# A change to a kernel

A Trainium2 kernel in raw Bass. Each change is traced through the code before it is run; then its result is given, and at the end why.

## The inputs

From the reference program:

~~~python
kernel_name = 'mk_adj_resnorm_d1_adj_r2_33b9d9'
_drawn_inputs = setup_inputs
def setup_inputs(seed: int=0):
    np.random.seed(seed)
    _w = jnp.asarray
    def _rec_inputs():
        import jax
        import jax.numpy as jnp
        _gk = jax.random.key(seed)
        x = -0.0001538 + 1 * jax.random.normal(jax.random.fold_in(_gk, 1), (16, 512, 384), jnp.float32)
        _a = jax.random.bernoulli(jax.random.fold_in(_gk, 2), 0.03125, (16, 512, 512))
        _a = jnp.logical_or(_a, jnp.swapaxes(_a, -1, -2))
        _a = jnp.logical_or(_a, jnp.eye(512, dtype=bool))
        _af = _a.astype(jnp.float32)
        _af = _af * jax.random.uniform(jax.random.fold_in(_gk, 3), (16, 512, 512), jnp.float32, 0.05, 4.42607)
        adj = _af
        return (x, adj)
    x, adj = _rec_inputs()
    def _L0_gnn_setup():
        import jax, jax.numpy as jnp
        import numpy as np
        NUM_HEADS = 12
        HIDDEN = 384
        HEAD = HIDDEN // NUM_HEADS
        SCALE = HIDDEN ** (-0.5)
        key = jax.random.key(seed)
        ks = jax.random.split(key, 8)
        B, N = (16, 256)
        std = HIDDEN ** (-0.5)
        return {'x': jax.random.normal(ks[0], (B, N, HIDDEN), dtype=jnp.float32), 'encoding_bias': jax.random.normal(ks[1], (B, N, N), dtype=jnp.float32), 'Wq': jax.random.normal(ks[2], (HIDDEN, HIDDEN), dtype=jnp.float32) * std, 'Wk': jax.random.normal(ks[3], (HIDDEN, HIDDEN), dtype=jnp.float32) * std, 'Wv': jax.random.normal(ks[4], (HIDDEN, HIDDEN), dtype=jnp.float32) * std, 'bv': jax.random.normal(ks[5], (HIDDEN,), dtype=jnp.float32) * 0.01, 'Wo': jax.random.normal(ks[6], (HIDDEN, HIDDEN), dtype=jnp.float32) * std, 'bo': jax.random.normal(ks[7], (HIDDEN,), dtype=jnp.float32) * 0.01}
    _L0_gnn_all = _L0_gnn_setup()
    _L0_gnn_in = {k: v for k, v in _L0_gnn_all.items() if k in ('Wq', 'Wk', 'Wv', 'bv', 'Wo', 'bo')}
    del _L0_gnn_all
    return {'x': x, 'adj': adj, 'L0_gnn_Wq': _L0_gnn_in['Wq'], 'L0_gnn_Wk': _L0_gnn_in['Wk'], 'L0_gnn_Wv': _L0_gnn_in['Wv'], 'L0_gnn_bv': _L0_gnn_in['bv'], 'L0_gnn_Wo': _L0_gnn_in['Wo'], 'L0_gnn_bo': _L0_gnn_in['bo']}
def setup_inputs(seed=0):
    import zlib
    import numpy as np
    out = dict(_drawn_inputs(seed))
    spreads = {}
    factors = {'L0_gnn_bv': 5.148, 'L0_gnn_bo': 5.682}
    for name, (base, spread) in spreads.items():
        noise = np.random.default_rng([zlib.crc32(name.encode()), seed]).standard_normal(out[name].shape)
        drawn = base * np.exp(spread * noise) if base else spread * noise
        out[name] = jnp.asarray(drawn.astype(out[name].dtype))
    for name, factor in factors.items():
        out[name] = (out[name] * factor).astype(out[name].dtype)
    return out
~~~

## The kernel

This version passes the check below. Parts that the changes do not touch are left out, as marked.

~~~python
from contextlib import ExitStack
import concourse.bass as bass
from concourse import mybir
F32 = mybir.dt.float32
F32R = mybir.dt.float32r
ALU = mybir.AluOpType
ACT = mybir.ActivationFunctionType
AX = mybir.AxisListType
B, N, D = 16, 512, 384
HEADS = 12
HD = D // HEADS
P = 128
SCALE = float(D) ** -0.5
EPS = 1e-5
BIG = 3.0e38
G = D // P
A = P // HD
NT = N // P
HALVES = 2
PER_HALF = NT // HALVES
UNITS = G * HALVES * A * PER_HALF
UNITS_G = UNITS // G
UNITS_H = UNITS_G // HALVES
NHALF = G * HALVES
HN = N // HALVES
BLOCKS = 3
STACK_DMAS = BLOCKS * 2 * A
SLOTS = 3
# ... lines 29 to 47 stand in the diff
    return not (first and rel < 0) and not (last and rel > 0)
def unit(u):
    g, r = divmod(u, UNITS_G)
# ... lines 51 to 71 stand in the diff
        engine.wait_ge(semaphore, count)
def wait_apart(engine, semaphore, count, carried, met):
    count = worked_out(engine, count)
    engine.wait_ge(carried, met)
    engine.wait_ge(semaphore, count)
def worked_out(engine, count):
    return count if isinstance(count, int) else engine.to_reg(count)
def vector_evacs(b, u):
    return b * len(VECTOR_UNITS) + sum(v <= u for v in VECTOR_UNITS) - (
        sum(v > UNITS + u for v in VECTOR_UNITS) if u < 0 else 0)
def scalar_evacs(b, u):
    scalar_units = [v for v in range(UNITS) if v not in VECTOR_UNITS]
    return b * len(scalar_units) + sum(v <= u for v in scalar_units) - (
        sum(v > UNITS + u for v in scalar_units) if u < 0 else 0)
def build(nc, x, adj, wq, wk, wv, bv, wo, bo, out):
    with ExitStack() as ctx:
        def sb(name, shape, dt=F32):
            return ctx.enter_context(nc.sbuf_tensor(name, shape, dt))
        def bank(name):
            return ctx.enter_context(nc.psum_tensor(name, [P, N], F32))
# ... lines 92 to 95 left out
        bv_rows, bo_rows = sb("bv_rows", [P, D]), sb("bo_rows", [P, D])
        w_hi, w_lo = sb("w_hi", [P, 4, G, D], F32R), sb("w_lo", [P, 4, G, D], F32R)
        x_rows = sb("x_rows", [P, NT, D])
        resid = sb("resid", [P, NT, D])
        xt_hi, xt_lo = sb("xt_hi", [P, G, N], F32R), sb("xt_lo", [P, G, N], F32R)
        kt_hi, kt_lo = sb("kt_hi", [P, 2, N], F32R), sb("kt_lo", [P, 2, N], F32R)
        qt_hi, qt_lo = sb("qt_hi", [P, 2, N], F32R), sb("qt_lo", [P, 2, N], F32R)
        k_stack = sb("k_stack", [BLOCKS * HD, G, A, N], F32R)
        q_stack = sb("q_stack", [BLOCKS * HD, G, A, N], F32R)
        adj_rows = sb("adj_rows", [P, NT, N])
        v_rows = sb("v_rows", [P, NT, D])
        neg_a = sb("neg_a", [P, SLOTS, N])
        p_rows = sb("p_rows", [P, SLOTS, N])
        pt = sb("pt", [P, 2, A * NT * HN])
        o_cols = sb("o_cols", [P, N])
        ot_hi, ot_lo = sb("ot_hi", [P, G, N], F32R), sb("ot_lo", [P, G, N], F32R)
        y = sb("y", [P, 2, D])
        neg_max, row_sum = sb("neg_max", [P, UNITS]), sb("row_sum", [P, UNITS])
        k_sum = sb("k_sum", [P, G])
        k_sum_heads = sb("k_sum_heads", [P, P], F32R)
        lin_next, lin = sb("lin_next", [P, UNITS]), sb("lin", [P, UNITS])
        adj_sum = sb("adj_sum", [P, NT])
# ... lines 118 to 120 left out
        recip_heads = sb("recip_heads", [P, UNITS_G, HD])
# ... lines 122 to 125 left out
        o_bank = bank("o_bank")
        chunk_banks = [bank(f"chunk_bank{i}") for i in range(BANKS)]
        w_loaded, bias_loaded, x_loaded, resid_loaded = map(sem, ("w_loaded", "bias_loaded", "x_loaded", "resid_loaded"))
        adj_loaded = [sem(f"adj_loaded{t}") for t in range(NT)]
        stack_loaded = [sem(f"stack_loaded{g}") for g in range(G)]
        stored = [sem(f"stored{i}") for i in range(2)]
        ident_ready, mask_cleared, mask_ready = sem("ident_ready"), sem("mask_cleared"), sem("mask_ready")
        w_turned, w_hi_ready, w_lo_ready = sem("w_turned"), sem("w_hi_ready"), sem("w_lo_ready")
        x_turned, x_hi_ready, x_lo_ready = sem("x_turned"), sem("x_hi_ready"), sem("x_lo_ready")
        kq_done, kq_hi_ready, kq_lo_ready = sem("kq_done"), sem("kq_hi_ready"), sem("kq_lo_ready")
        k_sum_ready, lin_done, lin_read = sem("k_sum_ready"), sem("lin_done"), sem("lin_read")
        v_done, v_ready = sem("v_done"), sem("v_ready")
        scores_done, max_done, exp_done = sem("scores_done"), sem("max_done"), sem("exp_done")
        turned, pt_by_vector, pt_by_scalar = sem("turned"), sem("pt_by_vector"), sem("pt_by_scalar")
        pv_done, adj_summed, lin_moved, stats = sem("pv_done"), sem("adj_summed"), sem("lin_moved"), sem("stats")
        recip_ready, r_done, r_ready = sem("recip_ready"), sem("r_done"), sem("r_ready")
        o_ready, o_hi_ready, o_lo_ready = sem("o_ready"), sem("o_hi_ready"), sem("o_lo_ready")
        norm_scalars = sem("norm_scalars")
        proj_done, norm_step, y_ready, resid_ready = sem("proj_done"), sem("norm_step"), sem("y_ready"), sem("resid_ready")
# ... lines 145 to 154 stand in the diff
                return u, 0
            return (None, 0) if last else (u - UNITS, 1)
        block = ctx.enter_context(nc.Block())
        def bodies(engine, body, last_part):
            body(0, True, False)
            with engine.Fori(1, B - 1) as b:
                body(b, False, False)
            body(B - 1, False, True)
            last_part()
        @block.sync
        def _(sp):
            def load_x(b):
                wait(sp, x_turned, G * b)
                sp.dma_start(x_rows[:, :, :], x[bass.ds(b, 1)].rearrange("o (t p) d -> p (o t) d", p=P)).then_inc(x_loaded, 16)
            def load_adj(b, t):
                sp.dma_start(adj_rows[:, t, :], adj[bass.ds(b, 1), t * P:(t + 1) * P, :].rearrange("o p n -> p (o n)")).then_inc(adj_loaded[t], 16)
            def load_resid(b):
                stores = worked_out(sp, 16 * (NT // 2) * b)
                wait(sp, norm_step, 4 * NT * b)
                for slot in stored:
                    wait(sp, slot, stores)
                sp.dma_start(resid[:, :, :], x[bass.ds(b, 1)].rearrange("o (t p) d -> p (o t) d", p=P)).then_inc(resid_loaded, 16)
            def stack(b, g):
                parts_made = worked_out(sp, 2 * G * b + 2 * g + 2)
                wait(sp, scores_done, UNITS * (b - 1) + UNITS_G * (g + 1))
                sp.wait_ge(kq_lo_ready, parts_made)
                for a in range(A):
                    own = slice(HD * a, HD * a + HD)
                    for to, parts in ((k_stack, (kt_hi, kt_lo, kt_hi)), (q_stack, (qt_hi, qt_hi, qt_lo))):
                        for j, part in enumerate(parts):
                            sp.dma_start(to[HD * j:HD * j + HD, g, a, :].bitcast(F32), part[own, g % 2, :].bitcast(F32)).then_inc(stack_loaded[g], 16)
            def store(b, t):
                sp.wait_ge(y_ready, NT * b + t + 1)
                sp.dma_start(out[bass.ds(b, 1), t * P:(t + 1) * P, :].rearrange("o p d -> p (o d)"), y[:, t % 2, :]).then_inc(stored[t % 2], 16)
            for w, src in enumerate((wq, wk, wv, wo)):
                sp.dma_start(w_rows[:, w, :, :], src.rearrange("(t p) i -> p t i", p=P)).then_inc(w_loaded, 16)
            load_x(0)
            for rows, src in ((bv_rows, bv), (bo_rows, bo)):
                sp.dma_start(rows[:, :], src.rearrange("(o d) -> o d", o=1).broadcast_to([P, D])).then_inc(bias_loaded, 16)
            for t in range(NT):
                load_adj(0, t)
            for g in range(G):
                stack(0, g)
            def body(b, first, last):
                if not last:
                    load_x(b + 1)
                if not first:
                    for t in range(NT):
                        store(b - 1, t)
                load_resid(b)
                if not last:
                    stack(b + 1, 0)
                    stack(b + 1, 1)
                    for half in range(HALVES):
                        sp.wait_ge(max_done, UNITS * b + UNITS - UNITS_H * (HALVES - 1 - half))
                        for n2 in range(PER_HALF):
                            load_adj(b + 1, half * PER_HALF + n2)
                    stack(b + 1, 2)
            def last_part():
                for t in range(NT):
                    store(B - 1, t)
                for slot in stored:
                    sp.wait_ge(slot, 16 * NT // 2 * B)
            bodies(sp, body, last_part)
        @block.gpsimd
        def _(pool):
            nc.gpsimd.memset(ident[:, :], 0.0).then_inc(mask_cleared, 1)
            nc.gpsimd.memset(head_mask[:, :], 0.0).then_inc(mask_cleared, 1)
            nc.gpsimd.memset(minus_half[:, :], -0.5).then_inc(mask_cleared, 1)
            pool.wait_ge(mask_cleared, 3)
# ... lines 225 to 227 left out
            for a in range(A):
                own = slice(HD * a, HD * a + HD)
                if a:
                    pool.wait_ge(mask_ready, a)
                nc.gpsimd.memset(head_mask[own, own], 1.0).then_inc(mask_ready, 1)
            def add_bias(b):
                pool.wait_ge(resid_loaded, 16 * (b + 1))
                nc.gpsimd.tensor_tensor(resid[:, :, :], resid[:, :, :], bo_rows[:, :].unsqueeze(1).broadcast_to([P, NT, D]),
                                        ALU.add).then_inc(resid_ready, 1)
            def spread(b, g):
                wait(pool, r_done, G * b + g)
                wait_apart(pool, stats, 6 * (G * b + g + 1), bias_loaded, 32)
                nc.gpsimd.tensor_copy(recip_heads[:, :, :], recip_live[:, :].unsqueeze(2).broadcast_to([P, UNITS_G, HD])).then_inc(recip_ready, 1)
            def low_part(b, g):
                pool.wait_ge(o_hi_ready, G * b + g + 1)
                nc.gpsimd.tensor_tensor(ot_lo[:, g, :], o_cols[:, :], ot_hi[:, g, :].bitcast(F32), ALU.subtract).then_inc(o_lo_ready, 1)
            def normalise(b, t):
                slot = t % 2
                wait_apart(pool, norm_step, 4 * (NT * b + t + 1), bias_loaded, 32)
                nc.gpsimd.tensor_scalar(neg_mean[:, slot, :], mv[:, slot, 0:1], -1.0, 0.0, ALU.mult, ALU.add).then_inc(norm_scalars, 1)
                nc.gpsimd.tensor_tensor(rstd[:, slot, :], variance[:, slot, :], minus_half[:, :], ALU.pow).then_inc(norm_scalars, 1)
                wait_apart(pool, norm_scalars, 2 * (NT * b + t + 1), bias_loaded, 32)
                nc.gpsimd.tensor_scalar(y[:, slot, :], y[:, slot, :], neg_mean[:, slot, :], rstd[:, slot, :], ALU.add, ALU.mult).then_inc(y_ready, 1)
            pool.wait_ge(mask_ready, A)
            pool.wait_ge(bias_loaded, 32)
            def body(b, first, last):
                if not first:
                    spread(b - 1, 2)
                    low_part(b - 1, 2)
                    for t in range(NT):
                        normalise(b - 1, t)
                add_bias(b)
                for g in range(G - 1):
                    spread(b, g)
                    low_part(b, g)
            def last_part():
                spread(B - 1, 2)
                low_part(B - 1, 2)
                for t in range(NT):
                    normalise(B - 1, t)
            bodies(pool, body, last_part)
        @block.tensor
        def _(pe):
            def turn_w(i, bank):
                w, t = divmod(i, G)
                for s in range(G):
                    last = pe.transpose(bank[:, s * P:(s + 1) * P], w_rows[:, w, s, t * P:(t + 1) * P], ident[:, :])
                last.then_inc(w_turned, 1)
            def turn_x(b, t, bank):
                pe.wait_ge(x_loaded, 16 * (b + 1))
# ... lines 278 to 295 stand in the diff
                for t in range(NT):
                    rows = slice(t * P, (t + 1) * P)
# ... lines 298 to 308 stand in the diff
                    last = pe.transpose(bank[:, t * P:(t + 1) * P], recip_heads[:, t * A:(t + 1) * A, :].rearrange("p a d -> p (a d)"), ident[:, :])
                last.then_inc(r_done, 1)
            def scores(b, u):
                g, half, a, n2, t = unit(u)
                if u % UNITS_G == 0:
                    pe.wait_ge(stack_loaded[g], 16 * STACK_DMAS * (b + 1))
                wait(pe, max_done, UNITS * b + u - 1)
                pe.matmul(score_bank[u % 2][:, :], q_stack[:, g, a, t * P:(t + 1) * P], k_stack[:, g, a, :],
                          start=True, stop=True).then_inc(scores_done, 1)
            def turn_p(b, u):
                pe.wait_ge(exp_done, UNITS * b + u + 1)
                if (u - 2) % UNITS in VECTOR_UNITS:
                    wait(pe, pt_by_vector, vector_evacs(b, u - 2))
                else:
                    wait(pe, pt_by_scalar, scalar_evacs(b, u - 2))
# ... lines 324 to 357 stand in the diff
                if chunk is not None:
                    kind, index, b = chunk
                    pe.wait_ge(*{
                        "w": (w_lo_ready, index + 1),
                        "x": (x_lo_ready, G * b + index + 1),
                        "k": (kq_lo_ready, 2 * G * b + 2 * index + 1),
                        "q": (kq_lo_ready, 2 * G * b + 2 * index + 2),
                        "lin": (lin_read, G * b + index + 1),
                        "v": (v_ready, NT * b + index + 1),
                        "o": (norm_step, 4 * (NT * b + index) + 1),
                        "r": (r_ready, G * b + index + 1),
# ... lines 369 to 379 stand in the diff
                for s in range(UNITS):
# ... lines 381 to 397 stand in the diff
            def exponential(b, u):
                act.wait_ge(max_done, UNITS * b + u + 1)
# ... lines 400 to 406 stand in the diff
                    nc.scalar.activation(w_hi[:, w, t, :], bank[:, 0:D], ACT.Copy, scale=SCALE if w == 0 else 1.0).then_inc(w_hi_ready, 1)
                if kind == "x":
                    act.wait_ge(x_turned, G * b + index + 1)
                    nc.scalar.activation(xt_hi[:, index, :], bank[:, :], ACT.Copy).then_inc(x_hi_ready, 1)
                if kind in ("k", "q"):
                    act.wait_ge(kq_done, 2 * G * b + 2 * index + 1 + (kind == "q"))
                    if kind == "k":
                        wait(act, stack_loaded[{0: 2, 1: 1, 2: 0}[index]], 16 * STACK_DMAS * (b + (index == 2)))
                        nc.scalar.activation(kt_hi[:, index % 2, :], bank[:, :], ACT.Copy, accum_out=k_sum[:, index:index + 1]).then_inc(kq_hi_ready, 1)
                    else:
                        nc.scalar.activation(qt_hi[:, index % 2, :], bank[:, :], ACT.Copy).then_inc(kq_hi_ready, 1)
                if kind == "r":
                    act.wait_ge(r_done, G * b + index + 1)
                    wait(act, o_lo_ready, G * b + index)
                    nc.scalar.activation(o_cols[:, :], bank[:, :], ACT.Copy).then_inc(r_ready, 1)
            def round_o(b, g):
                act.wait_ge(o_ready, G * b + g + 1)
                if g == 0:
                    wait(act, proj_done, NT * b)
                nc.scalar.activation(ot_hi[:, g, :], o_cols[:, :], ACT.Copy).then_inc(o_hi_ready, 1)
            def take_pt(b, u):
                g, half, a, n2, t = unit(u)
                h = g * HALVES + half
                act.wait_ge(turned, UNITS * b + u + 1)
# ... lines 431 to 438 stand in the diff
                for s in range(UNITS):
                    u, rel = ahead(s, AHEAD, last)
                    if u is not None:
# ... lines 442 to 454 stand in the diff
        def _(dve):
            def row_max(b, u):
                g, half, a, n2, t = unit(u)
                if u in (0, 1, UNITS_H, UNITS_H + 1):
                    dve.wait_ge(adj_loaded[t], 16 * (b + 1))
                wait(dve, exp_done, UNITS * b + u + 1 - SLOTS)
                wait_apart(dve, scores_done, UNITS * b + u + 1, adj_loaded[t], 16)
                nc.vector.tensor_tensor_reduce(neg_a[:, u % SLOTS, :], score_bank[u % 2][:, :], adj_rows[:, t, :], -1.0, BIG,
                                               ALU.add, ALU.min, neg_max[:, u:u + 1]).then_inc(max_done, 1)
            def chunk(b, kind, index, bank):
                if kind == "w":
                    w, t = divmod(index, G)
                    dve.wait_ge(w_hi_ready, index + 1)
                    nc.vector.scalar_tensor_tensor(w_lo[:, w, t, :], bank[:, 0:D], SCALE if w == 0 else 1.0,
                                                   w_hi[:, w, t, :].bitcast(F32), ALU.mult, ALU.subtract).then_inc(w_lo_ready, 1)
                if kind == "x":
                    dve.wait_ge(x_hi_ready, G * b + index + 1)
                    nc.vector.tensor_tensor(xt_lo[:, index, :], bank[:, :], xt_hi[:, index, :].bitcast(F32), ALU.subtract).then_inc(x_lo_ready, 1)
                if kind in ("k", "q"):
# ... lines 474 to 479 stand in the diff
                    dve.wait_ge(lin_done, G * b + index + 1)
                    of_heads = bank[:, :].rearrange("p (h n a d) -> p h a n d", h=HALVES, n=PER_HALF, a=A)[:, :, :, :, 0]
                    nc.vector.tensor_copy(lin_next[:, index * UNITS_G:(index + 1) * UNITS_G].rearrange("p (h a n) -> p h a n", h=HALVES, a=A),
                                          of_heads).then_inc(lin_read, 1)
                if kind == "v":
                    dve.wait_ge(v_done, NT * b + index + 1)
                    nc.vector.tensor_tensor(v_rows[:, index, :], bank[:, 0:D], bv_rows[:, :], ALU.add).then_inc(v_ready, 1)
                if kind == "o":
                    residual_norm(b, index, bank)
            def residual_norm(b, t, bank):
                done = 4 * (NT * b + t)
                slot = t % 2
                dve.wait_ge(proj_done, NT * b + t + 1)
                dve.wait_ge(resid_ready, b + 1)
                if t >= 2:
                    dve.wait_ge(stored[slot], 16 * (NT // 2 * b + t // 2))
                nc.vector.tensor_tensor(y[:, slot, :], bank[:, 0:D], resid[:, t, :], ALU.add).then_inc(norm_step, 1)
                dve.wait_ge(norm_step, done + 1)
                nc.vector.bn_stats(bn[:, slot, :], y[:, slot, :]).then_inc(norm_step, 1)
                wait_apart(dve, norm_step, done + 2, norm_step, 1)
                nc.vector.bn_aggr(mv[:, slot, :], bn[:, slot, :]).then_inc(norm_step, 1)
                dve.wait_ge(norm_step, done + 3)
                nc.vector.tensor_scalar(variance[:, slot, :], mv[:, slot, 1:2], EPS, None, ALU.add).then_inc(norm_step, 1)
            def sum_adj(b, half):
                nc.vector.tensor_reduce(adj_sum[:, half * PER_HALF:(half + 1) * PER_HALF],
                                        adj_rows[:, half * PER_HALF:(half + 1) * PER_HALF, :], AX.X, ALU.add).then_inc(adj_summed, 1)
            def move_lin(b):
                dve.wait_ge(lin_read, G * (b + 1))
                nc.vector.tensor_copy(lin[:, :], lin_next[:, :]).then_inc(lin_moved, 1)
            def reciprocals(b, g):
                cols = slice(g * UNITS_G, (g + 1) * UNITS_G)
                done = 6 * (G * b + g)
                def heads(ap):
                    return ap.rearrange("p (h a n) -> p h a n", h=HALVES, a=A)
                dve.wait_ge(exp_done, UNITS * b + (g + 1) * UNITS_G)
                dve.wait_ge(lin_moved, b + 1)
                dve.wait_ge(adj_summed, HALVES * (b + 1))
                nc.vector.tensor_tensor(heads(a_sum[:, :]), heads(lin[:, cols]),
                                        adj_sum[:, :].rearrange("p (h n) -> p h n", h=HALVES).unsqueeze(2).broadcast_to([P, HALVES, A, PER_HALF]),
# ... lines 519 to 521 left out
                dve.wait_ge(stats, done + 2)
                nc.vector.scalar_tensor_tensor(live[:, :], a_sum[:, :], 0.0, max_zero[:, :], ALU.is_equal, ALU.mult).then_inc(stats, 1)
                dve.wait_ge(stats, done + 4)
                nc.vector.tensor_scalar(live[:, :], live[:, :], -1.0, 1.0, ALU.mult, ALU.add).then_inc(stats, 1)
                dve.wait_ge(stats, done + 5)
                wait(dve, recip_ready, G * b + g)
                nc.vector.tensor_tensor(recip_live[:, :].rearrange("p (h n a) -> p h a n", h=HALVES, a=A), heads(recip[:, :]),
                                        heads(live[:, :]), ALU.mult).then_inc(stats, 1)
            def divide_o(b, g):
                dve.wait_ge(r_ready, G * b + g + 1)
                dve.wait_ge(pv_done, NHALF * b + (g + 1) * HALVES)
                nc.vector.tensor_tensor(o_cols[:, :], o_bank[:, :], o_cols[:, :], ALU.mult).then_inc(o_ready, 1)
            def take_pt(b, u):
                g, half, a, n2, t = unit(u)
                h = g * HALVES + half
                dve.wait_ge(turned, UNITS * b + u + 1)
                wait(dve, pv_done, NHALF * b + h - 1)
                nc.vector.tensor_copy(pt_tile(h)[:, a, :, n2 * P:(n2 + 1) * P],
# ... lines 540 to 547 stand in the diff
                for s in range(UNITS):
                    u, rel = ahead(s, AHEAD, last)
                    if u is not None:
                        row_max(b + rel, u)
                    if s == 0:
                        move_lin(b)
                    if s in ADJ_SUM_STEP:
# ... lines 555 to 572 stand in the diff
    import numpy as np
    import concourse.bacc as bacc
    from concourse.bass_utils import run_bass_kernel_spmd
    nc = bacc.Bacc("TRN2", target_bir_lowering=False, num_devices=1)
    given = {"x": x, "adj": adj, "wq": L0_gnn_Wq, "wk": L0_gnn_Wk, "wv": L0_gnn_Wv, "bv": L0_gnn_bv,
             "wo": L0_gnn_Wo, "bo": L0_gnn_bo}
    arrays = {name: np.ascontiguousarray(a) for name, a in given.items()}
    args = [nc.dram_tensor(name, a.shape, mybir.dt.from_np(a.dtype), kind="ExternalInput").ap() for name, a in arrays.items()]
    shape, dtype = OUTPUT
    out = nc.dram_tensor("out", shape, mybir.dt.from_np(np.dtype(dtype)), kind="ExternalOutput").ap()
    build(nc, *args, out)
    return run_bass_kernel_spmd(nc, [arrays], core_ids=[0]).results[0]["out"]
~~~

## The check

Each version is built for the chip and then run in the instruction-level simulator with its race detector on. The run must end, and the outputs must be finite and agree with the reference within bounds. A version can fail by a data race, a semaphore race, a deadlock, NaN or inf, wrong values, a read of memory that it has not written, or a refusal by the build. The simulator fills memory that was never written with NaN and refuses most reads of bytes that still belong to an earlier tile. The race detector takes semaphore waits and drains, with what follows from them, as order. Queue order serves between TensorE's matmuls and transposes, except in the row-tile case below; on another engine it does not order a compute instruction's write after an earlier compute instruction's read, whatever the distance. It also counts as data races, when nothing orders them, two engines on one PSUM bank and 32-partition quadrant, reads included; two matmuls from different row tiles of one tiling mode into one bank and quadrant; and two Pool instructions in which different Q7 cores both read or both write the same 16 partitions, the cores being counted from each operand's start partition. A wait on an engine's compute instruction covers its earlier compute instructions. Most reads of SBUF or PSUM bytes last written under another tensor's name are refused, padding included.

## Change 1, to the kernel above

~~~diff
--- before.py
+++ after.py
@@ -29,19 +29,21 @@
 SCORES_AHEAD = 3
 AHEAD = 2
 CHUNKS = [
-    (3, "r", 2, -1), (3, "v", 0, 0), (4, "v", 1, 0), (5, "v", 2, 0), (6, "v", 3, 0),
-    (8, "o", 0, -1), (10, "o", 1, -1), (11, "o", 2, -1), (12, "o", 3, -1),
-    (13, "x", 0, 1), (14, "x", 1, 1), (15, "x", 2, 1),
-    (18, "k", 0, 1), (19, "r", 0, 0), (20, "q", 0, 1), (22, "lin", 0, 1),
-    (23, "k", 1, 1), (26, "q", 1, 1), (28, "lin", 1, 1),
-    (34, "k", 2, 1), (35, "r", 1, 0), (37, "q", 2, 1), (39, "lin", 2, 1),
+    ((1, 2, 3), "v", 0, 0, 0), ((4,), "r", 2, -1, 2), ((4, 5, 6), "v", 1, 0, 1), ((6, 7, 8), "v", 2, 0, 0), ((8, 9, 10), "v", 3, 0, 1),
+    ((10,), "x", 0, 1, 2), ((11,), "x", 1, 1, 2), ((13,), "x", 2, 1, 2),
+    ((15, 16, 17), "k", 0, 1, 0), ((18, 19, 20), "q", 0, 1, 1), ((20,), "r", 0, 0, 2),
+    ((21, 22, 23), "o", 0, -1, 0), ((23,), "lin", 0, 1, 2), ((24, 25, 26), "o", 1, -1, 1), ((27, 28, 29), "o", 2, -1, 0),
+    ((30, 31, 32), "o", 3, -1, 1), ((33, 34, 35), "k", 1, 1, 0), ((36,), "r", 1, 0, 2), ((36, 37, 38), "q", 1, 1, 1),
+    ((39, 40, 41), "k", 2, 1, 0), ((40,), "lin", 1, 1, 2), ((42, 43, 44), "q", 2, 1, 1), ((46,), "lin", 2, 1, 2),
 ]
 VECTOR_READS_AFTER = 1
 BANKS = 3
-FIRST_CHUNKS = [("w", i) for i in range(4 * G)] + [("x", t) for t in range(G)] + [
-    (kind, g) for g in range(G) for kind in ("k", "q", "lin")]
-LAST_CHUNKS = [("r", 2)] + [("o", t) for t in range(NT)]
-PV_STEP = {8 * h + 9: (h, 0) for h in range(NHALF - 1)} | {1: (NHALF - 1, -1)}
+FIRST_CHUNKS = [(kind, index, i % BANKS) for i, (kind, index) in enumerate(
+    [("w", i) for i in range(4 * G)] + [("x", t) for t in range(G)] + [(kind, g) for g in range(G) for kind in ("k", "q", "lin")])]
+LAST_CHUNKS = [("r", 2, 2)] + [("o", t, t % 2) for t in range(NT)]
+PV_STEP = {(UNITS_H * h + 10 + m) % UNITS: (h, m, -((UNITS_H * h + 10 + m) // UNITS)) for h in range(NHALF) for m in range(NT)}
+ROUND_STEP = [33, 39, 7]
+DIVIDE_STEP = [22, 38, 6]
 ADJ_SUM_STEP = [4, 8]
 VECTOR_UNITS = [u for u in range(UNITS) if u % 3 == 1]
 def present(rel, first, last):
@@ -51,21 +53,17 @@
     half, r = divmod(r, UNITS_H)
     a, n2 = divmod(r, PER_HALF)
     return g, half, a, n2, half * PER_HALF + n2
-def chunk_bank(i):
-    return i % BANKS
-def before_in_bank(i, b, first, last):
-    for j in range(i - 1, -1, -1):
-        if chunk_bank(j) == chunk_bank(i) and present(CHUNKS[j][3], first, last):
-            return CHUNKS[j][1], CHUNKS[j][2], b + CHUNKS[j][3]
+def before_in_bank(bank, upto, b, first, last):
+    for steps, kind, index, rel, own in reversed(CHUNKS[:upto]):
+        if own == bank and present(rel, first, last):
+            return kind, index, b + rel
     if first:
-        return before_in_list(FIRST_CHUNKS, len(FIRST_CHUNKS), i, 0)
-    for j in range(len(CHUNKS) - 1, -1, -1):
-        if chunk_bank(j) == chunk_bank(i):
-            return CHUNKS[j][1], CHUNKS[j][2], b - 1 + CHUNKS[j][3]
-def before_in_list(chunks, upto, i, b):
-    for j in range(upto - 1, -1, -1):
-        if chunk_bank(j) == chunk_bank(i):
-            return *chunks[j], b
+        return before_in_list(FIRST_CHUNKS, len(FIRST_CHUNKS), bank, 0)
+    return [(kind, index, b - 1 + rel) for steps, kind, index, rel, own in CHUNKS if own == bank][-1]
+def before_in_list(chunks, upto, bank, b):
+    for kind, index, own in reversed(chunks[:upto]):
+        if own == bank:
+            return kind, index, b
     return None
 def wait(engine, semaphore, count):
     if not (isinstance(count, int) and count <= 0):
@@ -145,10 +143,10 @@
         def pt_tile(h):
             return pt[:, h % 2, :].rearrange("p (a m n) -> p a m n", a=A, m=NT)
         w_rows = pt[:, :, :].rearrange("p b f -> p (b f)")[:, 0:4 * G * D].rearrange("p (w t i) -> p w t i", w=4, t=G)
-        def body_chunks(step, first, last):
-            for i, (at, kind, index, rel) in enumerate(CHUNKS):
-                if at == step and present(rel, first, last):
-                    yield i, kind, index, rel
+        def done_chunks(step, first, last):
+            for steps, kind, index, rel, bank in CHUNKS:
+                if steps[-1] == step and present(rel, first, last):
+                    yield kind, index, rel, chunk_banks[bank]
         def ahead(step, lead, last):
             u = step + lead
             if u < UNITS:
@@ -278,18 +276,20 @@
                 for s in range(NT):
                     last = pe.transpose(bank[:, s * P:(s + 1) * P], x_rows[:, s, t * P:(t + 1) * P], ident[:, :])
                 last.then_inc(x_turned, 1)
-            def three_products(dst, pairs, done):
+            def three_products(dst, pairs, done, piece):
                 for n, (lhs, rhs) in enumerate(pairs):
-                    last = pe.matmul(dst, lhs, rhs, start=(n == 0), stop=(n == len(pairs) - 1))
-                last.then_inc(done, 1)
+                    if piece in (None, n * G // len(pairs)):
+                        last = pe.matmul(dst, lhs, rhs, start=(n == 0), stop=(n == len(pairs) - 1))
+                if piece in (None, G - 1):
+                    last.then_inc(done, 1)
             def parts(left, left_cols, right, right_cols):
                 return [(left[i][:, t, left_cols], right[j][:, t, right_cols])
                         for t in range(G) for i, j in ((0, 0), (0, 1), (1, 0))]
             def weight(w):
                 return (w_hi[:, w], w_lo[:, w])
-            def project_kq(b, w, g, bank):
+            def project_kq(b, w, g, bank, piece):
                 pe.wait_ge(x_lo_ready, G * (b + 1))
-                three_products(bank[:, :], parts(weight(w), slice(g * P, (g + 1) * P), (xt_hi, xt_lo), slice(0, N)), kq_done)
+                three_products(bank[:, :], parts(weight(w), slice(g * P, (g + 1) * P), (xt_hi, xt_lo), slice(0, N)), kq_done, piece)
             def linear_sums(b, g, bank):
                 pe.wait_ge(k_sum_ready, G * b + g + 1)
                 pe.wait_ge(kq_lo_ready, 2 * G * b + 2 * g + 2)
@@ -298,11 +298,11 @@
                     for n, part in enumerate((qt_hi, qt_lo)):
                         last = pe.matmul(bank[:, rows], part[:, g % 2, rows], k_sum_heads[:, :], start=(n == 0), stop=(n == 1))
                 last.then_inc(lin_done, 1)
-            def project_v(b, t, bank):
-                three_products(bank[:, 0:D], parts((xt_hi, xt_lo), slice(t * P, (t + 1) * P), weight(2), slice(0, D)), v_done)
-            def project_out(b, t, bank):
+            def project_v(b, t, bank, piece):
+                three_products(bank[:, 0:D], parts((xt_hi, xt_lo), slice(t * P, (t + 1) * P), weight(2), slice(0, D)), v_done, piece)
+            def project_out(b, t, bank, piece):
                 pe.wait_ge(o_lo_ready, G * (b + 1))
-                three_products(bank[:, 0:D], parts((ot_hi, ot_lo), slice(t * P, (t + 1) * P), weight(3), slice(0, D)), proj_done)
+                three_products(bank[:, 0:D], parts((ot_hi, ot_lo), slice(t * P, (t + 1) * P), weight(3), slice(0, D)), proj_done, piece)
             def turn_recip(b, g, bank):
                 pe.wait_ge(recip_ready, G * b + g + 1)
                 for t in range(NT):
@@ -324,34 +324,34 @@
                 for m in range(NT):
                     last = pe.transpose(turn_bank[u % 2][:, m * P:(m + 1) * P], p_rows[:, u % SLOTS, m * P:(m + 1) * P], ident[:, :])
                 last.then_inc(turned, 1)
-            def weigh_v(b, h):
+            def weigh_v(b, h, m):
                 g, half = divmod(h, HALVES)
-                if half == 0:
-                    wait(pe, o_ready, G * b + g)
                 if h == 0:
-                    pe.wait_ge(v_ready, NT * (b + 1))
-                pe.wait_ge(pt_by_vector, vector_evacs(b, UNITS_H * (h + 1) - 1))
-                pe.wait_ge(pt_by_scalar, scalar_evacs(b, UNITS_H * (h + 1) - 1))
-                tile = pt_tile(h)
-                for m in range(NT):
-                    for a in range(A):
-                        head = g * P + a * HD
-                        last = pe.matmul(o_bank[a * HD:(a + 1) * HD, half * HN:(half + 1) * HN], v_rows[:, m, head:head + HD],
-                                         tile[:, a, m, :], start=(m == 0), stop=(m == NT - 1), tile_position=(0, a * HD))
-                last.then_inc(pv_done, 1)
-            def chunk(b, kind, index, bank):
+                    pe.wait_ge(v_ready, NT * b + m + 1)
+                if m == 0:
+                    if half == 0:
+                        wait(pe, o_ready, G * b + g)
+                    pe.wait_ge(pt_by_vector, vector_evacs(b, UNITS_H * (h + 1) - 1))
+                    pe.wait_ge(pt_by_scalar, scalar_evacs(b, UNITS_H * (h + 1) - 1))
+                for a in range(A):
+                    head = g * P + a * HD
+                    last = pe.matmul(o_bank[a * HD:(a + 1) * HD, half * HN:(half + 1) * HN], v_rows[:, m, head:head + HD],
+                                     pt_tile(h)[:, a, m, :], start=(m == 0), stop=(m == NT - 1), tile_position=(0, a * HD))
+                if m == NT - 1:
+                    last.then_inc(pv_done, 1)
+            def chunk(b, kind, index, bank, piece=None):
                 if kind == "w":
                     turn_w(index, bank)
                 if kind == "x":
                     turn_x(b, index, bank)
                 if kind in ("k", "q"):
-                    project_kq(b, int(kind == "k"), index, bank)
+                    project_kq(b, int(kind == "k"), index, bank, piece)
                 if kind == "lin":
                     linear_sums(b, index, bank)
                 if kind == "v":
-                    project_v(b, index, bank)
+                    project_v(b, index, bank, piece)
                 if kind == "o":
-                    project_out(b, index, bank)
+                    project_out(b, index, bank, piece)
                 if kind == "r":
                     turn_recip(b, index, bank)
             def bank_free(chunk):
@@ -369,11 +369,11 @@
                     }[kind])
             pe.wait_ge(ident_ready, 1)
             pe.wait_ge(w_loaded, 64)
-            for i, (kind, index) in enumerate(FIRST_CHUNKS):
-                bank_free(before_in_list(FIRST_CHUNKS, i, i, 0))
+            for i, (kind, index, bank) in enumerate(FIRST_CHUNKS):
+                bank_free(before_in_list(FIRST_CHUNKS, i, bank, 0))
                 if kind == "k" and index == 0:
                     pe.wait_ge(w_lo_ready, 4 * G)
-                chunk(0, kind, index, chunk_banks[chunk_bank(i)])
+                chunk(0, kind, index, chunk_banks[bank])
             for u in range(SCORES_AHEAD):
                 scores(0, u)
             def body(b, first, last):
@@ -381,17 +381,20 @@
                     u, rel = ahead(s, SCORES_AHEAD, last)
                     if u is not None:
                         scores(b + rel, u)
-                    if s in PV_STEP and present(PV_STEP[s][1], first, last):
-                        weigh_v(b + PV_STEP[s][1], PV_STEP[s][0])
+                    if s in PV_STEP and present(PV_STEP[s][2], first, last):
+                        weigh_v(b + PV_STEP[s][2], *PV_STEP[s][0:2])
                     turn_p(b, s)
-                    for i, kind, index, rel in body_chunks(s, first, last):
-                        bank_free(before_in_bank(i, b, first, last))
-                        chunk(b + rel, kind, index, chunk_banks[chunk_bank(i)])
+                    for i, (steps, kind, index, rel, bank) in enumerate(CHUNKS):
+                        if s in steps and present(rel, first, last):
+                            if s == steps[0]:
+                                bank_free(before_in_bank(bank, i, b, first, last))
+                            chunk(b + rel, kind, index, chunk_banks[bank], steps.index(s) if len(steps) > 1 else None)
             def last_part():
-                weigh_v(B - 1, NHALF - 1)
-                for i, (kind, index) in enumerate(LAST_CHUNKS):
-                    bank_free(before_in_list(LAST_CHUNKS, i, i, B - 1) or before_in_bank(len(CHUNKS) + (i - len(CHUNKS)) % BANKS, B - 1, False, True))
-                    chunk(B - 1, kind, index, chunk_banks[chunk_bank(i)])
+                for m in range(NT):
+                    weigh_v(B - 1, NHALF - 1, m)
+                for i, (kind, index, bank) in enumerate(LAST_CHUNKS):
+                    bank_free(before_in_list(LAST_CHUNKS, i, bank, B - 1) or before_in_bank(bank, len(CHUNKS), B - 1, False, True))
+                    chunk(B - 1, kind, index, chunk_banks[bank])
             bodies(pe, body, last_part)
         @block.scalar
         def _(act):
@@ -400,7 +403,7 @@
                 wait(act, turned, UNITS * b + u + 1 - SLOTS)
                 nc.scalar.activation(p_rows[:, u % SLOTS, :], neg_a[:, u % SLOTS, :], ACT.Exp, bias=neg_max[:, u:u + 1],
                                      scale=-1.0, accum_out=row_sum[:, u:u + 1]).then_inc(exp_done, 1)
-            def chunk(b, kind, index, bank, i):
+            def chunk(b, kind, index, bank):
                 if kind == "w":
                     w, t = divmod(index, G)
                     act.wait_ge(w_turned, index + 1)
@@ -431,8 +434,8 @@
                 wait(act, pv_done, NHALF * b + h - 1)
                 nc.scalar.activation(pt_tile(h)[:, a, :, n2 * P:(n2 + 1) * P],
                                      turn_bank[u % 2][:, :].rearrange("p (m n) -> p m n", m=NT), ACT.Copy).then_inc(pt_by_scalar, 1)
-            for i, (kind, index) in enumerate(FIRST_CHUNKS):
-                chunk(0, kind, index, chunk_banks[chunk_bank(i)], i)
+            for kind, index, bank in FIRST_CHUNKS:
+                chunk(0, kind, index, chunk_banks[bank])
             for u in range(AHEAD):
                 exponential(0, u)
             def body(b, first, last):
@@ -442,13 +445,13 @@
                         exponential(b + rel, u)
                     if s not in VECTOR_UNITS:
                         take_pt(b, s)
-                    for i, kind, index, rel in body_chunks(s, first, last):
-                        chunk(b + rel, kind, index, chunk_banks[chunk_bank(i)], i)
-                    for i, kind, index, rel in body_chunks(s - VECTOR_READS_AFTER - 2, first, last):
-                        if kind == "r":
-                            round_o(b + rel, index)
+                    for kind, index, rel, bank in done_chunks(s, first, last):
+                        chunk(b + rel, kind, index, bank)
+                    if s in ROUND_STEP and not (first and s == ROUND_STEP[2]):
+                        g = ROUND_STEP.index(s)
+                        round_o(b - (g == 2), g)
             def last_part():
-                chunk(B - 1, "r", 2, chunk_banks[0], 0)
+                chunk(B - 1, "r", 2, chunk_banks[2])
                 round_o(B - 1, 2)
             bodies(act, body, last_part)
         @block.vector
@@ -474,6 +477,7 @@
                     hi, lo = (kt_hi, kt_lo) if kind == "k" else (qt_hi, qt_lo)
                     dve.wait_ge(kq_hi_ready, 2 * G * b + 2 * index + 1 + (kind == "q"))
                     if kind == "k":
+                        wait(dve, lin_done, G * b + index)
                         nc.vector.tensor_scalar(k_sum_heads[:, :], head_mask[:, :], k_sum[:, index:index + 1], None, ALU.mult).then_inc(k_sum_ready, 1)
                     nc.vector.tensor_tensor(lo[:, index % 2, :], bank[:, :], hi[:, index % 2, :].bitcast(F32), ALU.subtract).then_inc(kq_lo_ready, 1)
                 if kind == "lin":
@@ -540,8 +544,8 @@
                                       turn_bank[u % 2][:, :].rearrange("p (m n) -> p m n", m=NT)).then_inc(pt_by_vector, 1)
             dve.wait_ge(mask_ready, A)
             dve.wait_ge(bias_loaded, 32)
-            for i, (kind, index) in enumerate(FIRST_CHUNKS):
-                chunk(0, kind, index, chunk_banks[chunk_bank(i)])
+            for kind, index, bank in FIRST_CHUNKS:
+                chunk(0, kind, index, chunk_banks[bank])
             for u in range(AHEAD):
                 row_max(0, u)
             def body(b, first, last):
@@ -555,18 +559,18 @@
                         sum_adj(b, ADJ_SUM_STEP.index(s))
                     if s % UNITS_G == UNITS_G - 1:
                         reciprocals(b, s // UNITS_G)
-                    for i, kind, index, rel in body_chunks(s - VECTOR_READS_AFTER, first, last):
-                        chunk(b + rel, kind, index, chunk_banks[chunk_bank(i)])
-                    for i, kind, index, rel in body_chunks(s - VECTOR_READS_AFTER - 1, first, last):
-                        if kind == "r":
-                            divide_o(b + rel, index)
+                    for kind, index, rel, bank in done_chunks(s - VECTOR_READS_AFTER, first, last):
+                        chunk(b + rel, kind, index, bank)
+                    if s in DIVIDE_STEP and not (first and s == DIVIDE_STEP[2]):
+                        g = DIVIDE_STEP.index(s)
+                        divide_o(b - (g == 2), g)
                     if s in VECTOR_UNITS:
                         take_pt(b, s)
             def last_part():
                 divide_o(B - 1, 2)
-                for i, (kind, index) in enumerate(LAST_CHUNKS):
+                for kind, index, bank in LAST_CHUNKS:
                     if kind == "o":
-                        chunk(B - 1, kind, index, chunk_banks[chunk_bank(i)])
+                        chunk(B - 1, kind, index, chunk_banks[bank])
             bodies(dve, body, last_part)
 OUTPUT = ((B, N, D), "float32")
 def kernel(x, adj, L0_gnn_Wq, L0_gnn_Wk, L0_gnn_Wv, L0_gnn_bv, L0_gnn_Wo, L0_gnn_bo):
~~~

### Trace

1. Hunks in order.
- CHUNKS: entries become (steps, kind, index, rel, bank). k, q, v and o are split over three steps, on banks 0 and 1; r, x and lin use bank 2.
- FIRST_CHUNKS and LAST_CHUNKS carry banks. PV_STEP maps a step to (h, m, rel). ROUND_STEP and DIVIDE_STEP are new.
- `before_in_bank` and `before_in_list` search by bank.
- `done_chunks` replaces `body_chunks`, keyed on steps[-1].
- `three_products` takes `piece`; it increments kq_done, v_done or proj_done at the last piece only.
- `weigh_v` handles one m per call, on o_bank, v_rows and pt, with v_ready, o_ready and pv_done.
- The PE body and last part call pieces.
- ACT: `round_o` moves to steps 33, 39, 7 (ot_hi, o_hi_ready).
- DVE: a lin_done wait before k_sum_heads; `divide_o` moves to steps 22, 38, 6.
- No hunk touches the gpsimd block or the sync block.

2. Constants: UNITS=48, UNITS_G=16, UNITS_H=8, NHALF=6, NT=4, G=3. `n * G // len(pairs)` with nine pairs gives n=0..2 piece 0, 3..5 piece 1, 6..8 piece 2. start falls in piece 0, stop and the increment in piece 2. Each product runs once.

3. Can two chunks share a bank while one is unfinished? Bank 0: v0 1-3, v2 6-8, k0 15-17, o0 21-23, o2 27-29, k1 33-35, k2 39-41. Bank 1: v1 4-6, v3 8-10, q0 18-20, o1 24-26, o3 30-32, q1 36-38, q2 42-44. Bank 2: r2 4, x 10, 11, 13, r0 20, lin0 23, r1 36, lin1 40, lin2 46. No spans overlap, and `bank_free` at steps[0] names the preceding one. At b=0, v0 finds k2 in FIRST_CHUNKS (entry 21, bank 0), giving kq_lo_ready >= 5. At b=1 it finds k2 with b-1+1=1, giving 11. These agree with the increments.

4. weigh_v: h=0 runs at steps 10-13, h=1 18-21, h=2 26-29, h=3 34-37, h=4 42-45, h=5 at 2-5 of the next trip. Does h=2 start over o_bank before it is divided? At step 26 it waits o_ready >= 3b+1, from divide_o(b,0) at DVE step 22, which waits pv_done >= 6b+2, posted by h=1, m=3 at step 21. That chain is sound. For g=1, 37 then 38 then 42; for g=2, 5 then 6 then 10.

5. v_rows reuse: DVE writes v_rows[:,0] at step 4 after v_done >= 4b+1, posted by PE at step 3. The previous trip's reader, weigh_v(b-1,5,0), was at PE step 2. v1 is written at DVE step 7, its reader at step 3. The v_done wait covers the earlier PE matmuls. No race.

6. xt_hi: rewritten by ACT at step 10 after x_turned. v3 piece 2 precedes x0 in CHUNKS at PE step 10, so the last reader is covered.

7. k_sum_heads: k2 writes it at DVE step 42 after `wait(dve, lin_done, G * b + index)`; lin1 posts at PE step 40. Available in time. k1 writes at 36, after lin0 at 23.

8. Trip b=0 through the r chain. PE step 20 runs turn_recip(0,0), waiting recip_ready >= 1. Pool's body(0) is add_bias(0), spread(0,0), low_part(0,0), spread(0,1), low_part(0,1). spread(0,0) needs stats 6 from DVE step 15, so recip_ready reaches 1. divide_o at 22 and round_o at 33 let low_part(0,0) run; spread(0,1) follows before PE step 36. ACT's r1 wait, o_lo_ready >= 1, is met. round_o(0,1) at 39 releases low_part(0,1). Body 0 ends with recip_ready = 2 and no "o" chunk issued, since rel=-1 is absent.

9. Trip b=1: does Pool's order still match the moved "o" chunks? Pool's body(1) reads:
`spread(b - 1, 2)`, `low_part(b - 1, 2)`, `for t in range(NT): normalise(b - 1, t)`, `add_bias(b)`, then `spread(b, g)`.
spread(0,2) takes recip_ready to 3. PE step 4 runs turn_recip(0,2) with `>= 3`. ACT's r copy, divide_o(0,2) at DVE step 6 and round_o at ACT step 7 release low_part(0,2). Pool then stands at normalise(0,0), waiting norm_step >= 4*(0+0+1) = 4.

10. Who raises norm_step? Only `residual_norm`, called on DVE for kind "o". For batch 0, index 0, steps[-1]=23, so DVE reaches it at step 24 and waits proj_done >= 1. proj_done is posted by PE at piece 2 of o0, at step 23; pieces start at step 21.

11. PE in trip 1 reaches step 20 first. There ((20,), "r", 0, 0, 2) calls turn_recip(1,0): `pe.wait_ge(recip_ready, G * b + g + 1)` = 4. The fourth increment is spread(1,0). Pool issues that only after normalise(0,0..3) and add_bias(1). normalise(0,0) needs norm_step 4, which needs proj_done 1, which needs PE step 23, behind the wait at step 20.
So PE waits on Pool, Pool on DVE, DVE on PE. The numbers close: recip_ready stuck at 3, norm_step at 0, proj_done at 0.

12. Could anything break the cycle? normalise(0,3) even needs norm_step 16, from o3 at PE steps 30-32. add_bias(1) needs resid_loaded 32, and load_resid(1) waits norm_step >= 16 and the stores of batch 0, which also wait on those steps. No other code posts recip_ready or norm_step, and the omitted Pool lines sit in the setup before the bodies. Before the change, "o" stood at steps 8-12, ahead of r0 at 19, so the same Pool order was satisfied there.

13. Does another fault come earlier? ot_hi: round_o(b,0) at step 33 waits proj_done >= 4b, and o3 ends at 32. kt_hi slot 0 for k2 waits stack_loaded[0]; in body 0 SP has no stores and reaches stack(1,0) after load_resid(0). lin: move_lin at step 0 waits lin_read, whose lin2 increment on DVE follows reciprocals at step 47. Body 0 shows no race.

14. Weighing: the cycle of steps 9 to 11 depends on no timing; every schedule meets it in the first trip of the Fori. No earlier fault was found in the prologue or trip 0. The forecast is a deadlock, with PE held at step 20 of b=1 on recip_ready >= 4.

Verdict before the run: it deadlocks (chance of passing: 2 in 100).

### Result

The version deadlocked.

~~~text
DeadlockException: Deadlock detected!
simulate(): machine quiescent with 17 timeline(s) still parked — deadlock:
  Core 0: PL waits for DVE, DVE waits for PE, PE waits for PL.
  The program has branches, so an instruction said to be still to come may never run.
  Core 0: PL is stuck at I-491 (TensorScalarPtr, kernel.py:245): norm_step (Sem148) is 0 and must be >= 4. DVE I-4895 (TensorTensor, kernel.py:500) would add 1, but comes 17 instructions after I-4866, where DVE is stuck; 47 more instructions would add to i
~~~

## Trying a fix

Step 11 found it: Pool (PL), held with `norm_step` 0 against 4, is in `normalise(0, 0)`; DVE's I-4895 fits `residual_norm`'s first increment. The message is cut before PE's wait. Pool must issue `spread(b, 0)` before normalising, while `low_part(b, 0)` stays after it.

~~~diff
--- before.py
+++ after.py
@@ -253,10 +253,12 @@
                     spread(b - 1, 2)
                     low_part(b - 1, 2)
+                spread(b, 0)
+                if not first:
                     for t in range(NT):
                         normalise(b - 1, t)
                 add_bias(b)
-                for g in range(G - 1):
-                    spread(b, g)
-                    low_part(b, g)
+                low_part(b, 0)
+                spread(b, 1)
+                low_part(b, 1)
             def last_part():
                 spread(B - 1, 2)
~~~

`spread(b, 0)` needs statistics from DVE step 15 and r2 from PE step 4, so r0 passes at step 20 and the o chunks follow. Normalising precedes `low_part(b, 0)`, because DVE step 30 needs a store of y while `round_o(b, 0)` comes at ACT step 33. `r_done` and `recip_ready` still guard the moved buffers. The remaining risk is a race in later trips that the deadlock hid. Chance of passing: 83 in 100.

The patched version passed the check.

The run confirms the new Pool order and shows no race behind the deadlock; the patched version was not run on a chip. The patch cures the fault and adds no wait. `spread(b, 0)` only needs values ready before the first `normalise` can start, so it gives up no part of the change. Another place, moving `((20,), "r", 0, 0, 2)` behind the "o" entries, would also require moving `divide_o` and `weigh_v`.

## Why change 1 failed

Each engine runs its stream in order, and no awaited increment may sit behind a wait that can be met only by what the waiter issues after its own wait. The rule comes from the code's in-order streams and their waits. Before the change, the "o" entries stood ahead of `(19, "r", 0, 0)` in `CHUNKS`, which fitted Pool's order. The Trainium skill's hang page, "Debugging Trainium Hangs", lists an unsatisfiable set of semaphore waits as a cause of hangs, so a chip would hang too.

The trace in hindsight. Steps 9 to 11 decided it, and they hold; step 12 correctly excludes other suppliers. The first result showed that trip 0 and the prologue end without an earlier stop, but left the race arguments of steps 4 to 7 open for later trips. The patched version ran all trips and passed, so the check found no race there. No deciding step rests on left-out lines.

To carry over. When chunks are moved to other steps on one engine, list the order in which every helper engine serves them and check it again across the batch boundary. Here the first loop trip, not trip 0, is the one that pairs "o" of the previous batch with "r" of the current one.
